# A change to a kernel

A Trainium2 kernel in Tile for eight cores. Each change is traced through the code before it is run; then its result is given, and at the end why.

## The inputs

From the reference program:

~~~python
kernel_name = 'mk_perceiver_d1_seqx_r2_7343de'
~~~

The reference program's inputs, by name, type and shape, before any split over the cores:

~~~text
x: bfloat16 [16, 64, 512]
ctx_1024: bfloat16 [16, 1601, 512]
L0_xattn_Wq: bfloat16 [512, 512]
L0_xattn_bq: bfloat16 [512]
L0_xattn_Wkv: bfloat16 [512, 1024]
L0_xattn_bkv: bfloat16 [1024]
L0_xattn_Wout: bfloat16 [512, 512]
L0_xattn_bout: bfloat16 [512]
L0_attn_Wq: bfloat16 [512, 512]
L0_attn_Wk: bfloat16 [512, 512]
L0_attn_Wv: bfloat16 [512, 512]
L0_attn_Wo: bfloat16 [512, 512]
L0_ffn_w1: bfloat16 [8, 2048, 512]
L0_ffn_w2: bfloat16 [8, 512, 1024]
L0_ffn_router_w: bfloat16 [8, 512]
~~~

## The kernel

This version passes the check below. Parts that the changes do not touch are left out, as marked.

~~~python
import ml_dtypes
import numpy as np
import concourse.bass as bass
from concourse import mybir
BF = mybir.dt.bfloat16
F32 = mybir.dt.float32
AF = mybir.ActivationFunctionType
ALU = mybir.AluOpType
AX = mybir.AxisListType
GROUPS = [list(range(8))]
SCALE = 32 ** -0.5
LC = 1601
NJ = 13
CAP = 256
L_MIN, L_MAX = 1e-18, 1e30
I16 = mybir.dt.int16
I32 = mybir.dt.int32
def input_shard_spec():
    a = ("core_a", "core_b", "hbm")
    return {
        "x": (a, None, None),
        "ctx_1024": (a, None, None),
        "L0_ffn_w1": (a, None, None),
        "L0_ffn_w2": (a, None, None),
    }
# ... lines 26 to 47 left out
def setup(tc, ins, k):
# ... lines 49 to 51 left out
    k.wkv = [w.tile([128, 4, 128, 2], BF, name=f"wkv{g}") for g in range(4)]
    wkvs = ins["L0_xattn_Wkv"].rearrange("(k p) c -> p k c", p=128)
    k.ctxT = []
    for b in range(2):
        row = []
        for c in range(4):
            n = 512 if c < 3 else 80
            if b == 0 and c == 0:
                row.append([k.cx.tile([128, 4, 256], BF, name=f"ctxT0_0{i}") for i in range(2)])
            else:
                row.append(k.cx.tile([128, 4, n], BF, name=f"ctxT{b}_{c}"))
        k.ctxT.append(row)
    def load_ctx(b, c):
        t0, n = (c * 512, 512) if c < 3 else (LC - 80, 80)
        nc.sync.dma_start_transpose(out=k.ctxT[b][c][:], in_=ins["ctx_1024"][b, t0 : t0 + n, :])
    def load_wkv(g):
        eng = nc.scalar if g < 2 else nc.sync
        eng.dma_start(
            out=k.wkv[g][:].rearrange("p k c two -> p k (c two)"), in_=wkvs[:, :, g * 256 : (g + 1) * 256]
        )
    load_wkv(0)
    k.bkvrow = w.tile([1, 512, 2], BF, name="bkvrow")
# ... lines 74 to 79 left out
    k.xbt = w.tile([128, 512], BF, name="xbt")
# ... lines 81 to 83 left out
    cst = w.tile([128, table.shape[1]], BF, name="cst")
    nc.sync.dma_start(out=cst[:], in_=cst_d[:, :])
    def const(n):
        return cst[:, where[n][0] : where[n][1]]
# ... lines 88 to 90 left out
    k.bq = w.tile([1, 512], BF, name="bq")
    nc.sync.dma_start(out=k.bq[:], in_=ins["L0_xattn_bq"].rearrange("(o c) -> o c", o=1))
    k.wq = w.tile([128, 4, 512], BF, name="wq")
# ... lines 94 to 96 left out
    k.x16 = w.tile([64, 2, 512], BF, name="x16")
    nc.sync.dma_start(out=k.x16[:], in_=ins["x"].rearrange("b t c -> t b c"))
    k.rw = w.tile([8, 512], BF, name="rw")
    nc.sync.dma_start(out=k.rw[:], in_=ins["L0_ffn_router_w"][:, :])
    k.bout = w.tile([1, 512], BF, name="bout")
    nc.sync.dma_start(out=k.bout[:], in_=ins["L0_xattn_bout"].rearrange("(o c) -> o c", o=1))
    xh = k.cx.tile([128, 2, 256], BF, name="xh")
# ... lines 104 to 110 left out
    k.xres = k.cx.tile([128, 256], F32, name="xres")
    nc.gpsimd.tensor_tensor(k.xres[:], xh[:, 0, :], xh[:, 1, :], op=ALU.add)
    k.wo = w.tile([128, 4, 512], BF, name="wout")
    nc.sync.dma_start(out=k.wo[:], in_=ins["L0_xattn_Wout"].rearrange("(k p) c -> p k c", p=128))
    eye_d = nc.inline_tensor(np.eye(8).astype(ml_dtypes.bfloat16), name="eye_table")
    k.mine8 = w.tile([128, 8], BF, name="mine8")
# ... lines 117 to 120 left out
    for nm in ("Wk", "Wv", "Wq", "Wo"):
        t = w.tile([128, 4, 512], BF, name="lin" + nm)
# ... lines 123 to 126 left out
    k.w1T = w.tile([128, 4, 2048], BF, name="w1T")
# ... lines 128 to 131 left out
    k.w2T = w.tile([128, 8, 512], BF, name="w2T")
    nc.sync.dma_start_transpose(out=k.w2T[:], in_=ins["L0_ffn_w2"][0])
    k.swap = w.tile([128, 128], F32, name="swap")
    k.wv = w.tile([128, 4, 512], BF, name="wv")
# ... lines 136 to 139 left out
    k.nhalf = w.tile([128, 1], F32, name="nhalf")
    nc.gpsimd.memset(k.nhalf[:], -0.5)
    k.one = w.tile([1, 128], BF, name="one")
    nc.vector.memset(k.one[:], 1.0)
    k.scrap = w.tile([1, 1], F32, name="scrap")
# ... lines 145 to 147 left out
    k.slot = w.tile([128, CAP], I16, name="slot")
    nc.gpsimd.iota(k.slot[:], pattern=[[1, CAP]], base=4096, channel_multiplier=0)
    k.iota = w.tile([128, 513], I16, name="iota")
    nc.gpsimd.iota(k.iota[:], pattern=[[1, 513]], base=0, channel_multiplier=0)
def rstd(tc, k, mv, tag):
    nc = tc.nc
    ve = k.t.tile([128, 2], F32, name="ve_" + tag, tag="ve")
    nc.vector.tensor_scalar(ve[:, 0:1], mv[:, 1:2], 1e-5, None, op0=ALU.add)
    nc.gpsimd.tensor_tensor(ve[:, 1:2], ve[:, 0:1], k.nhalf[:], op=ALU.pow)
    return ve[:, 1:2]
def layernorm(tc, k, src, dst, tag, wait, rest=None):
    nc = tc.nc
    st = k.t.tile([128, 2, nc.vector.BN_STATS_DIM], F32, name="st_" + tag, tag="st")
    nc.vector.bn_stats(st[:, 0, :], src)
    yield wait
    sp = k.psM.tile([128, nc.vector.BN_STATS_DIM], F32, name="stp", tag="c")
    nc.tensor.matmul(sp[:], lhsT=k.swap[:], rhs=st[:, 0, :], start=True, stop=True)
    nc.vector.tensor_copy(st[:, 1, :], sp[:])
    mv = k.t.tile([128, nc.vector.BN_AGGR_DIM], F32, name="mv_" + tag, tag="mv")
# ... lines 167 to 169 left out
    if rest is not None:
        full = k.t.tile([128, 256], F32, name="full", tag="full")
        off = k.t.tile([128, 1], F32, name="off", tag="off")
# ... lines 173 to 176 left out
def transpose2(tc, k, src, name):
    nc = tc.nc
    tp = k.psM.tile([128, 2, 128], BF, name="tp", tag="c")
    for j in range(2):
        nc.tensor.transpose(tp[:, j, :], src[:, j * 128 : (j + 1) * 128], k.ident)
    out = k.t.tile([128, 2, 128], BF, name=name, tag="xT")
    nc.vector.tensor_copy(out[:], tp[:])
    return out
def kt_cols(xT, kt):
    return xT[:, kt % 2, 64 * (kt // 2) : 64 * (kt // 2) + 64]
def queries(tc, k):
    nc = tc.nc
    bp = k.psM.tile([128, 4], F32, name="bqp", tag="c")
# ... lines 190 to 197 left out
    k.bqc = k.w.tile([128, 4], F32, name="bqc")
    nc.vector.tensor_copy(k.bqc[:], bp[:])
    yield
    st = k.w.tile([128, nc.vector.BN_STATS_DIM], F32, name="st_q")
    nc.vector.bn_stats(st[:], k.xbt[:])
    mv = k.t.tile([128, nc.vector.BN_AGGR_DIM], F32, name="mv_q", tag="mv")
    nc.vector.bn_aggr(mv[:], st[:])
    rs = rstd(tc, k, mv, "q")
    xn = k.t.tile([128, 512], BF, name="xn1", tag="xn")
    nc.vector.tensor_scalar(xn[:], k.xbt[:], mv[:, 0:1], rs, op0=ALU.subtract, op1=ALU.mult)
    tp = k.psM.tile([128, 4, 128], BF, name="tpq", tag="c")
    for i in range(4):
        nc.tensor.transpose(tp[:, i, :], xn[:, i * 128 : (i + 1) * 128], k.ident)
    k.xnT = k.w.tile([128, 4, 128], BF, name="xn1T")
    nc.vector.tensor_copy(k.xnT[:], tp[:])
    yield
    k.QT = k.w.tile([128, 4, 2, 64], BF, name="QT")
    qp = k.psM.tile([128, 4, 128], F32, name="qp", tag="c")
# ... lines 216 to 230 left out
def key_bias(tc, k):
    nc = tc.nc
    p = k.psM.tile([128, 4], F32, name="bkp", tag="c")
# ... lines 234 to 241 left out
    k.bk32 = k.w.tile([128, 4], F32, name="bk32")
    nc.vector.tensor_copy(k.bk32[:], p[:])
def value_bias(tc, k):
    nc = tc.nc
    p = k.psM.tile([128, 512], F32, name="bvp", tag="c")
    nc.tensor.matmul(p[:], lhsT=k.one[:], rhs=k.bkvrow[:, :, 1], start=True, stop=True)
    k.bv = k.w.tile([128, 512], BF, name="bv")
    nc.scalar.activation(k.bv[:], p[:], AF.Copy)
def residual(tc, k, b, dst, stop):
    nc = tc.nc
    for i, (l, r) in enumerate(((k.ident[0:64, 0:64], k.x16[:, b, :]), (k.ones[0:1, 0:64], k.bout[:]))):
        for hh in range(2):
            nc.tensor.matmul(
                dst[64 * hh : 64 * hh + 64, :],
                lhsT=l,
                rhs=r[:, hh * 256 : (hh + 1) * 256],
                start=(i == 0),
                stop=(stop and i == 1),
                skip_group_check=True,
            )
def attention(tc, k, b, mid=lambda: None):
    nc = tc.nc
    KT, V = k.KT[b], k.V[b]
    spent = [0]
    def cost(ns):
        ns, spent[0] = ns + spent[0], 0
        return ns
    def kproj(c, gs):
        src = k.ctxT[b][c]
        for g in gs:
            p = k.psM.tile([128, 512], F32, name="kp", tag="kv")
            parts = [(p[:], src)] if type(src) is not list else [(p[:, i * 256 : (i + 1) * 256], src[i]) for i in range(2)]
            for dst, part in parts:
                for kt in range(4):
                    nc.tensor.matmul(
                        dst, lhsT=k.wkv[g][:, kt, :, 0], rhs=part[:, kt, :], start=(kt == 0), stop=(kt == 3)
                    )
                    if kt == (1 if len(parts) == 1 else 3) and part is parts[0][1]:
                        yield cost(525)
            nc.scalar.activation(
# ... lines 282 to 284 left out
    def kproj_tail():
        p = k.psM.tile([128, 4, 65], F32, name="kp", tag="kv")
# ... lines 287 to 294 left out
                )
        nc.vector.tensor_tensor(
            KT[:, :, 1536:LC], p[:], k.bk32[:].unsqueeze(2).to_broadcast([128, 4, 65]), op=ALU.add
        )
    def vproj(jt):
        c = jt // 4
        s0, n = ((jt % 4) * 128, 128) if jt < 12 else (15, 65)
        src = k.ctxT[b][c]
        if type(src) is list:
            src, s0 = src[jt // 2], s0 % 256
        p = k.psM.tile([128, 512], F32, name="vp", tag="kv")
        for kt in range(4):
            nc.tensor.matmul(
                p[0:n, :], lhsT=src[:, kt, s0 : s0 + n], rhs=k.wv[:, kt, :], start=(kt == 0), stop=(kt == 3)
            )
            if kt == 1:
                yield cost(525)
        nc.vector.tensor_tensor(V[0:n, jt, :], p[0:n, :], k.bv[0:n, :], op=ALU.add)
    def scores(u):
        jts = [2 * u, 2 * u + 1] if u < 6 else [12]
        n = 128 if u < 6 else 65
        m = len(jts)
        S = k.psA.tile([128, 4, 2, 4, 64], F32, name="S", tag="S")
        for ji, jt in enumerate(jts):
            for g in range(4):
                for r in range(4):
                    nc.tensor.matmul(
                        S[0:n, r, ji, g, :],
                        lhsT=KT[32 * r : 32 * r + 32, g, jt * 128 : jt * 128 + n],
                        rhs=k.QT[32 * r : 32 * r + 32, g, b, :],
                        start=True,
                        stop=True,
                    )
        P = k.pp.tile([128, 4, 2, 4, 64], BF, name="P", tag="P")
        for a in range(m) if b == 1 else (slice(0, m),):
            nc.scalar.activation(P[0:n, :, a], S[0:n, :, a], AF.Exp, scale=SCALE)
        return P, jts, n
    plan = [
        ((0, 1, 2, 3), 0, range(4)),
        ((4,), 1, range(2)),
        ((5,), 1, range(2, 4)),
        ((6, 7), 2, range(2)),
        ((8,), 2, range(2, 4)),
        ((9, 10), 3, ()),
        ((11, 12), 3, ()),
    ]
    OL = None
    Ps, sums = [], []
    for u, (jts, c, gs) in enumerate(plan):
        if u == 0:
            yield from kproj(c, gs)
        for jt in jts:
            yield from vproj(jt)
            yield cost(525)
        if u == 5:
            kproj_tail()
            yield cost(530)
        if u > 0:
            yield from kproj(c, gs)
        spent[0] = 400
        if u == 2:
            OL = k.psA.tile([128, 2, 4, 64], F32, name=f"O{b}", tag="O")
        if u in (2, 4, 6):
            for P, ts, n in Ps:
                for ji, jt in enumerate(ts):
                    pv(k, OL, V, jt, n, P[0:n, :, ji])
                    if b == 1 and u > 2:
                        denominators(k, OL, n, P[0:n, :, ji])
            Ps = []
            spent[0] = 1000
        if u in (3, 5):
            late = 1 if b == 0 else 0
            for a in sums[: len(sums) - late]:
                denominators(k, OL, 128, a)
            sums = sums[len(sums) - late :]
            spent[0] = 600
        P, ts, n = scores(u)
        Ps.append((P, ts, n))
        if u == 6:
            mid()
        elif b == 0 or u < 2:
            a = k.pp.tile([128, 4, 4, 64], BF, name="A", tag="A", bufs=4)
            eng = nc.vector if b == 0 else nc.gpsimd
            eng.tensor_tensor(a[:], P[:, :, 0], P[:, :, 1], op=ALU.add)
            sums.append(a[:])
            if b == 0 and u % 2 == 1:
                a = k.pp.tile([128, 4, 4, 64], BF, name="A", tag="A", bufs=4)
                nc.vector.tensor_tensor(a[:], sums[-2], sums[-1], op=ALU.add)
                sums[-2:] = [a[:]]
    def last():
        P, ts, n = Ps.pop()
        for a in sums:
            denominators(k, OL, 128, a)
        denominators(k, OL, n, P[0:n, :, 0])
        pv(k, OL, V, ts[0], n, P[0:n, :, 0])
        return normalise(tc, k, OL)
    return last
def pv(k, OL, V, jt, n, P):
    for g in range(4):
        for r in range(4):
            h = 4 * g + r
            k.nc.tensor.matmul(
                OL[32 * r : 32 * r + 32, 0, g, :],
                lhsT=V[0:n, jt, 32 * h : 32 * h + 32],
                rhs=P[:, r, g, :],
                start=(jt == 0 and g == 0),
                stop=(jt == 12 and g == 3),
                skip_group_check=True,
            )
def denominators(k, OL, n, P):
    for r in range(4):
        k.nc.tensor.matmul(
            OL[32 * r : 32 * r + 32, 1].rearrange("p g q -> p (g q)"),
            lhsT=k.ones[0:n, 0:32],
            rhs=P[:, r].rearrange("p g q -> p (g q)"),
            start=False,
            stop=False,
            skip_group_check=True,
        )
def normalise(tc, k, OL):
    nc = tc.nc
    ri = k.t.tile([128, 4, 64], F32, name="ri", tag="ri")
    O = k.t.tile([128, 4, 64], F32, name="Os", tag="full")
    OT = k.t.tile([128, 2, 4, 64], BF, name="OT", tag="OT")
    for h in range(2):
        g = slice(2 * h, 2 * h + 2)
        nc.vector.reciprocal(ri[:, g], OL[:, 1, g])
        nc.vector.tensor_tensor(OT[:, 0, g], OL[:, 0, g], ri[:, g], op=ALU.mult)
    nc.vector.tensor_tensor(O[:], OL[:, 0], ri[:], op=ALU.mult)
    nc.vector.tensor_tensor(OT[:, 1], O[:], OT[:, 0], op=ALU.subtract)
    return OT, ri
def softmax_flag(tc, k, ri, dst):
    nc = tc.nc
    sums = k.t.tile([128, 2], F32, name="lsum", tag="lsum")
    scrap = k.t.tile([128, 4, 64], BF, name="lscrap", tag="lscrap")
    minus = k.t.tile([128, 1], F32, name="lminus", tag="lminus")
    nc.vector.memset(minus[:], -1.0)
    nc.scalar.activation(scrap[:], ri[:], AF.Identity, bias=minus[:, 0:1], accum_out=sums[:, 0:1])
    nc.scalar.activation(scrap[:], ri[:], AF.Sign, scale=L_MAX, bias=minus[:, 0:1], accum_out=sums[:, 1:2])
    ok = k.t.tile([128, 2], F32, name="lok", tag="lok")
    nc.vector.tensor_scalar(ok[:, 0:1], sums[:, 0:1], 1 / L_MIN, None, op0=ALU.is_lt)
    nc.vector.scalar_tensor_tensor(ok[:, 1:2], sums[:, 1:2], 255.5, ok[:, 0:1], op0=ALU.is_gt, op1=ALU.mult)
    nc.vector.tensor_scalar(dst, ok[:, 1:2], -1.0, 1.0, op0=ALU.mult, op1=ALU.add)
def featuremap(tc, k, src, dst, shape, tag, alone):
    nc = tc.nc
    mn = k.t.tile(shape, F32, name="fm_mn" + tag, tag="fm_mn" + tag)
    if alone:
        nc.scalar.activation(mn[:], src, AF.Relu, scale=-1.0)
    else:
        nc.vector.tensor_scalar(mn[:], src, 0.0, -1.0, op0=ALU.min, op1=ALU.mult)
    ex = k.t.tile(shape, F32, name="fm_ex" + tag, tag="fm_ex" + tag)
    nc.scalar.activation(ex[:], mn[:], AF.Exp, scale=-1.0)
    nc.vector.scalar_tensor_tensor(dst, src, 0.0, ex[:], op0=ALU.max, op1=ALU.add)
def run(steps):
    while True:
        try:
            next(steps)
        except StopIteration as done:
            return done.value
class Fill:
    def __init__(self, steps):
        self.steps, self.debt, self.result, self.done = steps, 0, None, False
    def take(self, ns):
        self.debt += ns
        while self.debt > 0 and not self.done:
            try:
                self.debt -= next(self.steps)
            except StopIteration as end:
                self.result, self.done = end.value, True
    def finish(self):
        self.take(1e9)
        return self.result
def weave(steps, fill, least=-1e9):
    while True:
        try:
            ns = next(steps)
            fill.debt = max(fill.debt, least)
            fill.take(ns)
        except StopIteration as done:
            return done.value
def chain(tc, k, b, OT, ri, X=None):
    nc = tc.nc
    ps = k.psM
    alone = X is not None
    t2 = "kv" if alone else "c"
    def stage(bank, lhs, rhs, first, n=4):
        for i in range(n):
            for hh in range(2):
                nc.tensor.matmul(
                    bank[64 * hh : 64 * hh + 64, :],
                    lhsT=lhs(i),
                    rhs=rhs[:, i % 4, hh * 256 : (hh + 1) * 256],
                    start=(first and i == 0),
                    stop=(i == n - 1),
                    skip_group_check=True,
                )
    if alone:
        residual(tc, k, b, X, False)
    yield 1500 if alone else 2400
    if alone:
        x1 = X
        stage(X, lambda i: OT[:, i // 4, i % 4, :], k.wo, False, 8)
    else:
        xp = ps.tile([128, 256], F32, name="xp", tag="c")
        if k.xres is None:
            residual(tc, k, b, xp, False)
        stage(xp, lambda i: OT[:, i // 4, i % 4, :], k.wo, k.xres is not None, 8)
        x1 = k.t.tile([128, 256], F32, name="x1", tag="x1")
        if k.xres is None:
            nc.vector.tensor_copy(x1[:], xp[:])
        else:
            nc.vector.tensor_add(x1[:], xp[:], k.xres[:])
    xn = k.t.tile([128, 256], BF, name="xn2", tag="xn")
    yield from layernorm(tc, k, x1[:], xn[:], f"a{b}", 600 if alone else 1600)
    yield 1700 if alone else 2000
    xT = transpose2(tc, k, xn, "xn2T")
    yield 450
    kp = ps.tile([128, 256], F32, name="lkp", tag=t2)
    stage(kp, lambda i: kt_cols(xT, i), k.lin["Wk"], True)
    kf = k.t.tile([128, 256], BF, name="kf", tag="kf")
    featuremap(tc, k, kp[:], kf[:], [128, 256], "k", alone)
    if not alone:
        yield 1300
    vp = ps.tile([128, 256], F32, name="lvp", tag=t2)
    stage(vp, lambda i: kt_cols(xT, i), k.lin["Wv"], True)
    vb = k.vbig[b]
    nc.scalar.activation(vb[:, :, 0:32], vp[:].rearrange("p (h d) -> p h d", d=32), AF.Copy)
    if not alone:
        yield 800
    qp = ps.tile([128, 4, 64], F32, name="lqp", tag="c")
    for g in range(4):
        for kt in range(4):
            nc.tensor.matmul(
                qp[:, g, :],
                lhsT=k.lin["Wq"][:, kt, g * 128 : (g + 1) * 128],
                rhs=kt_cols(xT, kt),
                start=(kt == 0),
                stop=(kt == 3),
            )
    qf = k.t.tile([128, 4, 64], BF, name="qf", tag="qf")
    featuremap(tc, k, qp[:], qf[:], [128, 4, 64], "q", alone)
    yield 400 if alone else 1500
    kvbd = k.t.tile([128, 4, 4, 33], BF, name="kvbd", tag="kvbd")
    hm = k.hm.unsqueeze(1).unsqueeze(3).to_broadcast([128, 2, 4, 33])
    for hh in range(2):
        h0 = 64 * hh
        if not alone and hh == 1:
            yield 500
        kvp = ps.tile([128, 2, 4, 33], F32, name="kvp", tag=t2)
        for j in range(2):
            nc.tensor.matmul(
                kvp[:, j].rearrange("p h d -> p (h d)"),
                lhsT=kf[h0 : h0 + 64, j * 128 : (j + 1) * 128],
                rhs=vb[h0 : h0 + 64, 4 * j : 4 * j + 4, :].rearrange("p h d -> p (h d)"),
                start=True,
                stop=True,
            )
        nc.vector.tensor_tensor(kvbd[:, 2 * hh : 2 * hh + 2], kvp[:], hm, op=ALU.mult)
    yield 900
    npm = ps.tile([128, 2, 4, 33], F32, name="npm", tag=t2)
    for j in range(2):
        for hh in range(2):
            nc.tensor.matmul(
                npm[64 * hh : 64 * hh + 64, j].rearrange("p h d -> p (h d)"),
                lhsT=qf[:, 2 * hh + j, :],
                rhs=kvbd[:, 2 * hh + j].rearrange("p h d -> p (h d)"),
                start=True,
                stop=True,
            )
    rd = k.t.tile([128, 2, 4], F32, name="rd", tag="rd")
    nc.vector.tensor_scalar(rd[:], npm[:, :, :, 32], 1e-6, None, op0=ALU.add)
    nc.vector.reciprocal(rd[:], rd[:])
    at = k.t.tile([128, 256], BF, name="at", tag="at")
    normed = nc.vector.tensor_tensor(
        at[:].rearrange("p (j h d) -> p j h d", j=2, h=4),
        npm[:, :, :, 0:32],
        rd[:].unsqueeze(3).to_broadcast([128, 2, 4, 32]),
        op=ALU.mult,
    )
    pay = k.t.tile([128, 10], BF, name="pay", tag="pay")
    with tc.issue_after(normed.ins):
        softmax_flag(tc, k, ri, pay[:, 8:9])
    yield 1000 if alone else 1700
    aT = transpose2(tc, k, at, "aT")
    yield 450 if alone else 900
    if alone:
        x2 = X
        stage(X, lambda i: kt_cols(aT, i), k.lin["Wo"], False)
    else:
        op = ps.tile([128, 256], F32, name="lop", tag="c")
        stage(op, lambda i: kt_cols(aT, i), k.lin["Wo"], True)
        x2 = k.t.tile([128, 256], F32, name="x2", tag="x2")
        nc.vector.tensor_add(x2[:], op[:], x1[:])
    x3 = k.t.tile([128, 256], BF, name="x3", tag="x3")
    x3r = k.t.tile([128, 256], BF, name="x3r", tag="x3r")
    yield from layernorm(tc, k, x2[:], x3[:], f"f{b}", 600 if alone else 1500, x3r[:])
    if alone:
        nc.scalar.activation(k.x2l[b][:], X[:], AF.Copy)
    else:
        nc.gpsimd.tensor_copy(k.x2l[b][:], x2[:])
    nc.gpsimd.tensor_copy(pay[:, 9:10], k.w2T[:, 7, 511:512])
    yield 2100 if alone else 2000
    tp = ps.tile([128, 2, 2, 128], BF, name="tp3", tag="c")
    for i, part in enumerate((x3, x3r)):
        if i == 1:
            yield 700
        for j in range(2):
            nc.tensor.transpose(tp[:, i, j, :], part[:, j * 128 : (j + 1) * 128], k.ident)
    x3T = k.t.tile([128, 2, 2, 128], BF, name="xn3T", tag="xn3T")
# ... lines 604 to 607 left out
def allgather(tc, k, every, mine, pat):
    with tc.collective(replica_groups=GROUPS, shared_outs=[every], sems=1) as cc:
        (r,) = cc.sems
        inc = cc.remote_dma_broadcast_einops(every, mine, remote_sem=r, repeat=pat)
        cc.wait_inc(r, inc, acquire=[every])
def gather_tokens(tc, k, evx, evm, x3, pay):
    with tc.collective(replica_groups=GROUPS, shared_outs=[evx[:], evm[:]], sems=2) as cc:
        a, m = cc.sems
        pat = "R p f -> S p R f"
        inc_x = cc.remote_dma_broadcast_einops(evx[:], x3[:], remote_sem=a, repeat=pat)
        inc_m = cc.remote_dma_broadcast_einops(evm[:], pay[:], remote_sem=m, repeat=pat)
        cc.wait_inc(a, inc_x, acquire=[evx[:]])
        cc.wait_inc(m, inc_m, acquire=[evm[:]])
def alltoall(tc, k, recv, send, pat):
    with tc.collective(replica_groups=GROUPS, shared_outs=[recv], sems=1) as cc:
        (r,) = cc.sems
        inc = cc.remote_dma_broadcast_einops(recv, send, remote_sem=r, rearrange=pat)
        cc.wait_inc(r, inc, acquire=[recv])
def router(tc, k, xTs, sel):
    nc = tc.nc
    gp = k.psM.tile([128, 8], F32, name="gp", tag="c")
    for hh in range(2):
        for i, xT in enumerate(xTs):
            for kt in range(4):
                nc.tensor.matmul(
                    gp[64 * hh : 64 * hh + 64, :],
                    lhsT=kt_cols(xT, kt),
                    rhs=k.rwT[:, kt, :],
                    start=(i == 0 and kt == 0),
                    stop=(i == len(xTs) - 1 and kt == 3),
                )
    lg = gp
    mx = k.t.tile([128, 8], F32, name="mx", tag="mx")
    nc.vector.max(mx[:], lg[:])
    nc.vector.tensor_scalar(sel, lg[:], mx[:, 1:2], None, op0=ALU.is_ge)
    sh = k.t.tile([128, 8], F32, name="sh", tag="sh")
    nc.vector.tensor_scalar(sh[:], lg[:], mx[:, 0:1], None, op0=ALU.subtract)
    ex = k.t.tile([128, 8], F32, name="rex", tag="rex")
    sm = k.t.tile([128, 1], F32, name="rsm", tag="rsm")
    nc.scalar.activation(ex[:], sh[:], AF.Exp, accum_out=sm[:])
    return sel, ex, sm
def combine_weights(tc, k, b, route):
    nc = tc.nc
    sel, ex, sm = route
    nc.vector.reciprocal(sm[:], sm[:])
    cb = k.t.tile([128, 8], F32, name="cb", tag="cb")
    nc.vector.tensor_tensor(cb[:], sel, ex[:], op=ALU.mult)
    nc.vector.tensor_scalar(cb[:], cb[:], sm[:, 0:1], 0.5, op0=ALU.mult, op1=ALU.mult)
    D = k.D[b]
    for e in range(8):
        nc.gpsimd.tensor_scalar(D[:, e, :], k.id64, cb[:, e : e + 1], None, op0=ALU.mult)
    return D
def positions(tc, k, f, ev):
    nc = tc.nc
    tmp = f.tile([128, 8, 8], BF, name="seltmp", tag="seltmp")
# ... lines 663 to 665 left out
    mn = f.tile([128, 8], F32, name="mine", tag="mine")
    nc.vector.tensor_reduce(mn[:], tmp[:], axis=AX.X, op=ALU.add)
    mb = f.tile([128, 2, 8], BF, name="mineb", tag="mineb")
    nc.vector.tensor_copy(mb[:, 0, :], mn[:])
    inc = f.tile([128, 8], F32, name="minc", tag="minc")
# ... lines 671 to 673 left out
def slots(tc, k, f, mask, ps, tag, half=lambda ins: None):
    nc = tc.nc
    mn, mb, _ = mask
    pp = ps.tile([128, 24], F32, name="posp", tag=tag, bufs=1)
    nc.tensor.matmul(pp[:, 0:8], lhsT=k.tri, rhs=mb[:, 0, :], start=True, stop=False)
    nc.tensor.matmul(pp[:, 0:8], lhsT=k.low, rhs=mb[:, 1, :], start=False, stop=True)
    pos = f.tile([128, 8], F32, name="pos", tag="pos")
    nc.vector.scalar_tensor_tensor(pos[:], mn[:], 4096.0, pp[:, 0:8], op0=ALU.mult, op1=ALU.add)
    oh = f.tile([128, 8, CAP], BF, name="oh", tag="oh", bufs=1)
    for c in range(8):
        made = nc.vector.tensor_scalar(oh[:, c, :], k.slot[:], pos[:, c : c + 1], None, op0=ALU.is_equal)
        if c == 3:
            half(made.ins)
    return oh, made
def token_map(tc, k, f, oh, ps, tag, bufs=2):
    nc = tc.nc
    ns = CAP // 128
    tp = ps.tile([128, ns, 2], F32, name="tokp", tag=tag, bufs=bufs)
# ... lines 692 to 700 left out
    tk = f.tile([128, ns], F32, name="tk", tag="tk")
    nc.vector.tensor_reduce(tk[:], tp[:], axis=AX.X, op=ALU.add)
    oht = f.tile([128, ns, 512], BF, name="oht", tag="oht", bufs=1)
# ... lines 704 to 706 left out
def general_flag(tc, k, f, b, ev, ps, tag):
    nc = tc.nc
    se = f.tile([128, 16], BF, name="flagin", tag="flagin")
    ne = f.tile([128, 8], F32, name="flagn", tag="flagn")
# ... lines 711 to 713 left out
    fp = ps.tile([128, 16], F32, name="flagp", tag=tag, bufs=1)
    nc.tensor.matmul(fp[:], lhsT=k.ones, rhs=se[:], start=True, stop=True)
    fl = f.tile([1, 16], F32, name="flagf", tag="flagf")
    nc.vector.tensor_scalar(fl[:, 0:8], fp[0:1, 0:8], 2.0 * CAP, None, op0=ALU.is_gt)
    nc.vector.tensor_scalar(fl[:, 8:16], fp[0:1, 8:16], 0.0, None, op0=ALU.is_gt)
    nc.vector.tensor_reduce(k.flag[0:1, b : b + 1], fl[:], axis=AX.X, op=ALU.add)
def ffn_gather(tc, k, ev, oh, f, banks, dve=True):
    nc = tc.nc
    xs = f.tile([128, 2, 2, CAP], BF, name="xs", tag="xs", bufs=1)
    gx = [ps.tile([128, 2, CAP], F32, name=f"gx{dh}", tag=tag) for dh, (ps, tag) in enumerate(banks)]
    for dt in range(2):
        for c in range(8):
            for dh in range(2):
                h0 = 64 * dh
                nc.tensor.matmul(
                    gx[dh][:, dt, :],
                    lhsT=ev[h0 : h0 + 64, c, dt * 128 : (dt + 1) * 128],
                    rhs=oh[h0 : h0 + 64, c, :],
                    start=(dt == 0 and c == 0),
                    stop=(dt == 1 and c == 7),
                    skip_group_check=True,
                )
            if c == 7 and not dve:
                for dh in range(2):
                    nc.scalar.activation(xs[:, dh, dt], gx[dh][:, dt], AF.Copy)
# ... lines 739 to 744 left out
def ffn_hidden(tc, k, b, xs):
    nc = tc.nc
    f = k.f2
    y = f.tile([128, 8, CAP], BF, name="y", tag="y", bufs=1)
    for i in range(8):
        gp = k.psF.tile([128, CAP], F32, name="gate", tag="g")
        up = k.psF.tile([128, CAP], F32, name="up", tag="u")
# ... lines 752 to 762 left out
        th = f.tile([128, CAP], BF, name="th", tag="th")
        nc.scalar.activation(th[:], gp[:], AF.Tanh, scale=0.5)
        sg = f.tile([128, CAP], F32, name="sg", tag="sg")
        nc.vector.scalar_tensor_tensor(sg[:], th[:], 1.0, gp[:], op0=ALU.add, op1=ALU.mult)
        if b == 0 and i < 7:
            us = f.tile([128, CAP], F32, name="us", tag="us")
# ... lines 769 to 773 left out
def ffn_out(tc, k, b, y, oht):
# ... lines 775 to 777 left out
    yo = f.tile([128, ns, 512], BF, name="yo", tag="yo", bufs=1)
    for st in range(ns):
        o2 = k.psF.tile([128, 512], F32, name="o2", tag="gu"[st % 2])
# ... lines 781 to 790 left out
    send = k.fy.tile([128, 8, 256], BF, name="ysend", tag="ysend", bufs=1)
    for half in range(2):
        zs = [k.psF.tile([128, 2, 256], F32, name="z", tag="gu"[i]) for i in range(2)]
        for st in range(ns):
            for i in range(2):
                for ci in range(2):
                    c = half * 4 + i * 2 + ci
                    for hh in range(2):
                        nc.tensor.matmul(
                            zs[i][64 * hh : 64 * hh + 64, ci, :],
                            lhsT=oht[:, st, c * 64 : (c + 1) * 64],
                            rhs=yo[:, st, hh * 256 : (hh + 1) * 256],
                            start=(st == 0 and ci == 0),
                            stop=(st == ns - 1 and ci == 1),
                            skip_group_check=True,
                        )
            yield 525
        for i in range(2):
            cp = half * 2 + i
            if i == 0 and b == 1:
                nc.vector.tensor_copy(send[:, cp * 2 : cp * 2 + 2, :], zs[i][:])
            else:
                nc.scalar.activation(send[:, cp * 2 : cp * 2 + 2, :], zs[i][:], AF.Copy)
    return send
def finish(tc, k, b, recv, D, out, ps, tag):
    nc = tc.nc
    fp = ps.tile([128, 256], F32, name="fp", tag=tag, bufs=1)
    for e in range(8):
        for hh in range(2):
            h0 = 64 * hh
            nc.tensor.matmul(
                fp[h0 : h0 + 64, :],
                lhsT=D[h0 : h0 + 64, e, :],
                rhs=recv[h0 : h0 + 64, e, :],
                start=(e == 0),
                stop=(e == 7),
            )
    fin = k.fy.tile([128, 256], BF, name="fin", tag="fin")
    nc.vector.tensor_add(fin[:], fp[:], k.x2l[b][:])
    fe = k.fy.tile([128, 8, 256], BF, name="fe", tag="fe", bufs=1)
    allgather(tc, k, fe[:], fin[:], "R p f -> S p R f")
    ov = out.rearrange("(R b) t (hh f) -> b hh t R f", b=2, hh=2)
    for hh in range(2):
        nc.sync.dma_start(out=ov[b, hh], in_=fe[64 * hh : 64 * hh + 64])
PIECES = ((0, 256), (256, 128), (384, 128))
def ffn_out_split(tc, k, y, oht, recvs, cc):
    nc = tc.nc
    f = k.f2
    yo, send = [], []
    for j, (c0, n) in enumerate(PIECES):
        yo.append(f.tile([128, 2, n], BF, name=f"yo{j}", tag=f"yos{j}", bufs=1))
        send.append(f.tile([128, 8, n // 2], BF, name=f"ysend{j}", tag=f"ysend{j}", bufs=1))
    def second(j, st):
        c0, n = PIECES[j]
        o2 = k.psF.tile([128, n], F32, name="o2", tag="gu"[st])
        for kt in range(8):
            nc.tensor.matmul(
                o2[:],
                lhsT=y[:, kt, st * 128 : (st + 1) * 128],
                rhs=k.w2T[:, kt, c0 : c0 + n],
                start=(kt == 0),
                stop=(kt == 7),
            )
        if st == 0:
            nc.scalar.activation(yo[j][:, st, :], o2[:], AF.Copy)
        else:
            nc.vector.tensor_copy(yo[j][:, st, :], o2[:])
    def scatter(j):
        m = PIECES[j][1] // 2
        z = [k.psF.tile([128, 4, m], F32, name="z", tag="gu"[i]) for i in range(2)]
        for i in range(2):
            for st in range(2):
                for ci in range(4):
                    c = i * 4 + ci
                    for q in range(2):
                        nc.tensor.matmul(
                            z[i][64 * q : 64 * q + 64, ci, :],
                            lhsT=oht[:, st, c * 64 : (c + 1) * 64],
                            rhs=yo[j][:, st, q * m : (q + 1) * m],
                            start=(st == 0 and ci == 0),
                            stop=(st == 1 and ci == 3),
                            skip_group_check=True,
                        )
            if i == 0:
                nc.vector.tensor_copy(send[j][:, 0:4, :], z[i][:])
            else:
                nc.scalar.activation(send[j][:, 4:8, :], z[i][:], AF.Copy)
        inc = cc.remote_dma_broadcast_einops(
            recvs[j][:], send[j][:], remote_sem=cc.sems[j], rearrange="R p S f -> S p R f"
        )
        cc.wait_inc(cc.sems[j], inc, acquire=[recvs[j][:]])
    second(0, 0)
    second(0, 1)
    second(1, 0)
    second(1, 1)
    scatter(0)
    second(2, 0)
    second(2, 1)
    scatter(1)
    scatter(2)
def finish_split(tc, k, b, j, recv, fin, fe, cc):
    nc = tc.nc
    c0, n = PIECES[j]
    r0, c0, m = 64 * (c0 // 256), c0 % 256, n // 2
    for q in range(2):
        h0 = 64 * q
        fp = k.psM.tile([128, m], F32, name="fp", tag="kv")
        for e in range(8):
            nc.tensor.matmul(
                fp[r0 : r0 + 64, :],
                lhsT=k.D[b][h0 : h0 + 64, e, :],
                rhs=recv[h0 : h0 + 64, e, :],
                start=(e == 0),
                stop=(e == 7),
            )
        nc.vector.tensor_add(
            fin[r0 : r0 + 64, q * m : (q + 1) * m],
            fp[r0 : r0 + 64, :],
            k.x2l[b][r0 : r0 + 64, c0 + q * m : c0 + (q + 1) * m],
        )
    every = fe[r0 : r0 + 64]
    sem = cc.sems[len(PIECES) + j]
    inc = cc.remote_dma_broadcast_einops(every, fin[r0 : r0 + 64], remote_sem=sem, repeat="R p f -> S p R f")
    cc.wait_inc(sem, inc, acquire=[every])
def slow_attention(tc, k, b):
    nc = tc.nc
    KT, V = k.KT[b], k.V[b]
    mx = k.sl.tile([64, 16, 4], F32, name="smx", tag="smx")
    for g in range(4):
        for r in range(4):
            for c in range(4):
                n = 512 if c < 3 else 65
                sp = k.psM.tile([64, 512], F32, name="sp", tag="kv")
                nc.tensor.matmul(
                    sp[:, 0:n],
                    lhsT=k.QT[32 * r : 32 * r + 32, g, b, :],
                    rhs=KT[32 * r : 32 * r + 32, g, c * 512 : c * 512 + n],
                    start=True,
                    stop=True,
                )
                nc.vector.reduce_max(mx[:, 4 * g + r, c : c + 1], sp[:, 0:n], axis=AX.X)
    nm = k.sl.tile([64, 16], F32, name="snm", tag="snm")
    nc.vector.reduce_max(nm[:], mx[:], axis=AX.X)
    nc.vector.tensor_scalar(nm[:], nm[:], -1.0, None, op0=ALU.mult)
    hl = k.sl.tile([64, 4, 2, 16], BF, name="shl", tag="shl")
    nc.vector.tensor_copy(hl[:, 0, 0, :], nm[:])
    nc.vector.tensor_tensor(hl[:, 0, 1, :], nm[:], hl[:, 0, 0, :], op=ALU.subtract)
    for i in range(1, 4):
        nc.vector.tensor_copy(hl[:, i], hl[:, 0])
    mt = k.psM.tile([128, 64], BF, name="smt", tag="kv")
    nc.tensor.transpose(mt[:], hl[:].rearrange("q i j h -> q (i j h)"), k.ident[0:64, 0:64])
    mbd = k.sl.tile([128, 4, 64], BF, name="smbd", tag="smbd")
    mts = k.sl.tile([128, 64], BF, name="smts", tag="smts")
    nc.vector.tensor_copy(mts[:], mt[:])
    nc.vector.tensor_tensor(
        mbd[:],
        mts[:].unsqueeze(1).to_broadcast([128, 4, 64]),
        k.selm.unsqueeze(2).to_broadcast([128, 4, 64]),
        op=ALU.mult,
    )
    O = k.psS.tile([128, 2, 4, 64], F32, name="sO", tag="sO")
    for jt in range(NJ):
        n = 128 if jt < 12 else 65
        S = k.psS.tile([128, 4, 512], F32, name="sS", tag="sS")
        for r in range(4):
            nc.tensor.matmul(
                S[0:n, r, 0:256],
                lhsT=k.ones[32 * r : 32 * r + 32, 0:n],
                rhs=mbd[32 * r : 32 * r + 32].rearrange("p g q -> p (g q)"),
                start=True,
                stop=False,
                skip_group_check=True,
            )
        for g in range(4):
            for r in range(4):
                nc.tensor.matmul(
                    S[0:n, r, g * 64 : (g + 1) * 64],
                    lhsT=KT[32 * r : 32 * r + 32, g, jt * 128 : jt * 128 + n],
                    rhs=k.QT[32 * r : 32 * r + 32, g, b, :],
                    start=False,
                    stop=(g == 3),
                    skip_group_check=True,
                )
        P = k.sl.tile([128, 4, 256], BF, name="sP", tag="sP")
        nc.scalar.activation(P[0:n], S[0:n, :, 0:256], AF.Exp, scale=SCALE)
        Ph = P[0:n].rearrange("p r (g q) -> p r g q", g=4)
        pv(k, O, V, jt, n, Ph)
        denominators(k, O, n, Ph)
    return normalise(tc, k, O)
def dense_ffn(tc, k, b, ev):
    nc = tc.nc
    xa = k.sl.tile([128, 2, 2, 8, 64], BF, name="xa", tag="xa")
    for c in range(8):
        tp = k.psM.tile([128, 2, 128], BF, name="dtp", tag="kv")
# ... lines 985 to 989 left out
    y = k.sl.tile([128, 8, 512], BF, name="dy", tag="dy")
    for i in range(8):
        gp = k.psM.tile([128, 512], F32, name="dgate", tag="kv")
        up = k.psS.tile([128, 512], F32, name="dup", tag="sO")
# ... lines 994 to 1002 left out
        th = k.sl.tile([128, 512], BF, name="dth", tag="dth")
        nc.scalar.activation(th[:], gp[:], AF.Tanh, scale=0.5)
        sg = k.sl.tile([128, 512], F32, name="dsg", tag="dsg")
        nc.vector.scalar_tensor_tensor(sg[:], th[:], 1.0, gp[:], op0=ALU.add, op1=ALU.mult)
        nc.vector.tensor_tensor(y[:, i, :], sg[:], up[:], op=ALU.mult)
    send = k.sl.tile([128, 8, 256], BF, name="dsend", tag="dsend")
    for c in range(8):
        o2 = k.psM.tile([128, 256], F32, name="do2", tag="kv")
# ... lines 1011 to 1021 left out
def slow_path(tc, k, out):
    for b in range(2):
        OT, ri = slow_attention(tc, k, b)
        X = k.psS.tile([128, 256], F32, name="sX", tag="sO") if b == 1 else None
        x3, pay, route = run(chain(tc, k, b, OT, ri, X))
        ev = k.sl.tile([128, 8, 256], BF, name="sev", tag="sev")
        evm = k.sl.tile([128, 8, 10], BF, name="sevm", tag="sevm")
        gather_tokens(tc, k, ev, evm, x3, pay)
        D = combine_weights(tc, k, b, route)
        send = dense_ffn(tc, k, b, ev)
        recv = k.sl.tile([128, 8, 256], BF, name="srecv", tag="srecv")
        alltoall(tc, k, recv[:], send[:], "R p S f -> S p R f")
        k.fy = k.sl
        finish(tc, k, b, recv, D, out, k.psM, "c")
def kernel(tc, ins, outs):
    nc = tc.nc
# ... lines 1038 to 1040 left out
    with (
        tc.sbuf_pool(name="w", bufs=1) as w,
        tc.sbuf_pool(name="t", bufs=1) as t,
        tc.psum_pool(name="psM", bufs=1) as psM0,
    ):
        k.w, k.t = w, t
        class PS:
            def tile(self, shape, dt, name, tag, bufs=None):
                return psM0.tile(shape, dt, name=name, tag=tag, bufs=2 if tag == "kv" else 1)
        k.psM = PS()
        k.x2l = [w.tile([128, 256], BF, name=f"x2l{b}") for b in range(2)]
        k.D = [w.tile([128, 8, 64], BF, name=f"D{b}") for b in range(2)]
        k.vbig = [w.tile([128, 8, 33], BF, name=f"vbig{b}") for b in range(2)]
        k.KT = [w.tile([128, 4, LC], BF, name=f"KT{b}") for b in range(2)]
        k.V = [w.tile([128, NJ, 512], BF, name=f"V{b}") for b in range(2)]
        k.flag = w.tile([1, 2], F32, name="flag")
        flagi = w.tile([1, 1], I32, name="flagi")
        with tc.sbuf_pool(name="f1", bufs=1) as f1:
            k.f1 = f1
            evs = [f1.tile([128, 8, 256], BF, name=f"ev{b}") for b in range(2)]
            evm = [f1.tile([128, 8, 10], BF, name=f"evm{b}") for b in range(2)]
            with (
                tc.sbuf_pool(name="cx", bufs=1) as cx,
                tc.psum_pool(name="psA", bufs=1) as psA,
                tc.sbuf_pool(name="pp", bufs=2) as pp,
            ):
                k.cx, k.psA, k.pp = cx, psA, pp
                setup(tc, ins, k)
                order = tc.manual_schedule(engines={mybir.EngineType.PE})
                with order:
                    warm = psM0.tile([128, 512], F32, name="warm", tag="c")
                    wz = pp.tile([128, 512], BF, name="wz", tag="P")
                    nc.vector.memset(wz[:], 0.0)
                    for i in range(7):
                        nc.tensor.matmul(warm[:], lhsT=wz[:, 0:128], rhs=wz[:], start=True, stop=True)
                    key_bias(tc, k)
                    att0 = attention(tc, k, 0)
                    q = queries(tc, k)
                    for i in range(4):
                        next(att0)
                    value_bias(tc, k)
                    for i in range(6):
                        next(att0)
                    next(q)
                    for i in range(2):
                        next(att0)
                    next(q)
                    for i in range(2):
                        next(att0)
                    run(q)
                    for i in range(6):
                        next(att0)
                    rp = k.psM.tile([128, 4, 8], BF, name="rwp", tag="c")
                    for kt in range(4):
                        nc.tensor.transpose(rp[:, kt, :], k.rw[:, kt * 128 : (kt + 1) * 128], k.ident[0:8, 0:8])
                    k.rwT = w.tile([128, 4, 8], BF, name="rwT")
                    nc.vector.tensor_copy(k.rwT[:], rp[:])
                    for i in range(8):
                        next(att0)
                    last = run(att0)
                    gx0 = []
                    def mid():
                        gx0.append(ffn_gather(tc, k, evs[0], oh0, f1, [(k.psM, "kv"), (k.psM, "kv")], False))
                        for i in range(8):
                            next(gx0[0])
                    att1 = Fill(attention(tc, k, 1, mid))
                    att1.take(1800)
                    OT, ri = last()
                    x3, pay, route = weave(chain(tc, k, 0, OT, ri), att1, 0)
                    gather_tokens(tc, k, evs[0], evm[0], x3, pay)
                    combine_weights(tc, k, 0, route)
                    att1.debt = 0
                    att1.take(900)
                    mask = positions(tc, k, f1, evm[0])
                    with tc.issue_after(mask[2].ins):
                        att1.take(2000)
                    def half(ins):
                        with tc.issue_after(ins):
                            att1.debt = 0
                            att1.take(1000)
                    oh0, made = slots(tc, k, f1, mask, k.psM, "c", half)
                    with tc.issue_after(made.ins):
                        last = att1.finish()
                    OT, ri = last()
            with (
                tc.psum_pool(name="psF", bufs=2, reuse_waits="tile") as psF,
                tc.sbuf_pool(name="fy", bufs=2, reuse_waits="tile") as fy,
            ):
                k.psF, k.fy, k.f2 = psF, fy, fy
                recv0 = fy.tile([128, 8, 256], BF, name="yrecv0", bufs=1)
                rsplit = [
                    fy.tile([128, 8, n // 2], BF, name=f"yrecv1{j}", bufs=1) for j, (_, n) in enumerate(PIECES)
                ]
                def first():
                    xs = yield from gx0[0]
                    y = yield from ffn_hidden(tc, k, 0, xs)
                    oht0 = token_map(tc, k, f1, oh0, psF, "u")
                    yield 500
                    return (yield from ffn_out(tc, k, 0, y, oht0))
                with tc.manual_schedule(engines={mybir.EngineType.PE}):
                    fill = Fill(first())
                    X = psF.tile([128, 256], F32, name="X", tag="f", bufs=1)
                    x3, pay, route = weave(chain(tc, k, 1, OT, ri, X), fill, 0)
                    gather_tokens(tc, k, evs[1], evm[1], x3, pay)
                    combine_weights(tc, k, 1, route)
                    fill.debt = 0
                    fill.take(2600)
                    mask = positions(tc, k, fy, evm[1])
                    oh1, _ = slots(tc, k, fy, mask, k.psM, "c")
                    fill.debt = 0
                    fill.take(700)
                    xs1 = run(ffn_gather(tc, k, evs[1], oh1, fy, [(k.psM, "kv"), (k.psM, "kv")]))
                    send = fill.finish()
                    alltoall(tc, k, recv0[:], send[:], "R p S f -> S p R f")
                    oht1 = token_map(tc, k, fy, oh1, k.psM, "c")
                    hidden = ffn_hidden(tc, k, 1, xs1)
                    for i in range(8):
                        next(hidden)
                    general_flag(tc, k, fy, 0, evm[0], k.psM, "kv")
                    for i in range(8):
                        next(hidden)
                    general_flag(tc, k, fy, 1, evm[1], k.psM, "kv")
                    nc.vector.tensor_tensor(k.flag[:, 0:1], k.flag[:, 0:1], k.flag[:, 1:2], op=ALU.add)
                    nc.vector.tensor_copy(flagi[:], k.flag[:, 0:1])
                    for i in range(6):
                        next(hidden)
                    finish(tc, k, 0, recv0, k.D[0], out, psF, "f")
                    y1 = run(hidden)
                    fins = [fy.tile([128, n], BF, name=f"fin1{j}", bufs=1) for j, (_, n) in enumerate(PIECES)]
                    fes = [evs[0][:, :, c0 % 256 : c0 % 256 + n] for c0, n in PIECES]
                    ov = out.rearrange("(R b) t c -> b t R c", b=2)[1]
                    bufs = [a[:] for a in rsplit] + [evs[0][:]]
                    with tc.collective(replica_groups=GROUPS, shared_outs=bufs, sems=2 * len(PIECES)) as cc:
                        ffn_out_split(tc, k, y1, oht1, rsplit, cc)
                        for j in range(len(PIECES)):
                            finish_split(tc, k, 1, j, rsplit[j], fins[j], fes[j], cc)
                    for j in range(2):
                        eng = nc.scalar if j == 0 else nc.sync
                        eng.dma_start(out=ov[:, :, j * 256 : (j + 1) * 256], in_=evs[0][64 * j : 64 * j + 64])
        flag = nc.values_load(flagi[0:1, 0:1], min_val=0, max_val=64)
        with tc.If(flag > 0):
            with tc.psum_pool(name="psS", bufs=1) as psS0, tc.sbuf_pool(name="sl", bufs=1) as sl0:
                class One:
                    def __init__(self, pool):
                        self.pool = pool
                    def tile(self, shape, dt, name, tag, bufs=None):
                        return self.pool.tile(shape, dt, name=name, tag=tag, bufs=1)
# ... lines 1188 to 1191 left out
~~~

## The check

Each version is built for the chip and then run in the instruction-level simulator with its race detector on. The run must end, and the outputs must be finite and agree with the reference within bounds. A version can fail by a data race, a semaphore race, a deadlock, NaN or inf, wrong values, a read of memory that it has not written, or a refusal by the build. The simulator fills memory that was never written with NaN and refuses most reads of bytes that still belong to an earlier tile. Tile gives a tile its slot at its first write; tiles of one tag take their slots in the order in which the code first writes them, while other ready work may be reordered; a deadlock over slots is found when the kernel is built.

## Change 1, to the kernel above

~~~diff
--- before.py
+++ after.py
@@ -358,12 +358,12 @@
             for P, ts, n in Ps:
                 for ji, jt in enumerate(ts):
                     pv(k, OL, V, jt, n, P[0:n, :, ji])
-                    if b == 1 and u > 2:
+                    if b == 1 and u > 2 and jt > 5:
                         denominators(k, OL, n, P[0:n, :, ji])
             Ps = []
             spent[0] = 1000
         if u in (3, 5):
-            late = 1 if b == 0 else 0
+            late = 1 if b == 0 or u == 3 else 0
             for a in sums[: len(sums) - late]:
                 denominators(k, OL, 128, a)
             sums = sums[len(sums) - late :]
@@ -372,7 +372,7 @@
         Ps.append((P, ts, n))
         if u == 6:
             mid()
-        elif b == 0 or u < 2:
+        elif b == 0 or u < 3:
             a = k.pp.tile([128, 4, 4, 64], BF, name="A", tag="A", bufs=4)
             eng = nc.vector if b == 0 else nc.gpsimd
             eng.tensor_tensor(a[:], P[:, :, 0], P[:, :, 1], op=ALU.add)
@@ -892,22 +892,18 @@
     nc = tc.nc
     c0, n = PIECES[j]
     r0, c0, m = 64 * (c0 // 256), c0 % 256, n // 2
+    fp = k.psM.tile([128, n], F32, name="fp", tag="kv")
     for q in range(2):
         h0 = 64 * q
-        fp = k.psM.tile([128, m], F32, name="fp", tag="kv")
         for e in range(8):
             nc.tensor.matmul(
-                fp[r0 : r0 + 64, :],
+                fp[r0 : r0 + 64, q * m : (q + 1) * m],
                 lhsT=k.D[b][h0 : h0 + 64, e, :],
                 rhs=recv[h0 : h0 + 64, e, :],
                 start=(e == 0),
                 stop=(e == 7),
             )
-        nc.vector.tensor_add(
-            fin[r0 : r0 + 64, q * m : (q + 1) * m],
-            fp[r0 : r0 + 64, :],
-            k.x2l[b][r0 : r0 + 64, c0 + q * m : c0 + (q + 1) * m],
-        )
+    nc.vector.tensor_add(fin[r0 : r0 + 64, :], fp[r0 : r0 + 64, :], k.x2l[b][r0 : r0 + 64, c0 : c0 + n])
     every = fe[r0 : r0 + 64]
     sem = cc.sems[len(PIECES) + j]
     inc = cc.remote_dma_broadcast_einops(every, fin[r0 : r0 + 64], remote_sem=sem, repeat="R p f -> S p R f")
~~~

### Trace

**Step 1, the diff by hunk.**
- Hunk 1a, `attention`: denominators taken straight from P for b=1 now also need `jt > 5`. Touches the `O1` bank (`OL[:, 1]`).
- Hunk 1b: `late` becomes 1 for b=1 at u=3 as well. Touches list `sums`.
- Hunk 1c: b=1 also makes an `A` tile at u=2, on GpSimd. Touches tag `A` (4 slots) and tag `P` (2 slots).
- Hunk 2, `finish_split`: one `fp` of `[128, n]` in tag `kv` replaces two of `[128, m]`. q=0 fills columns 0:m and q=1 fills m:2m. One `tensor_add` replaces two, writing `fin` over n columns.

**Step 2, is every key tile counted once in the b=1 denominators?** Run by hand:
- u=0 and u=1: `sums` becomes [a0, a1], covering jt 0..3.
- u=2: pv of jt 0..3, with no denominators because `u > 2` is false. Scores for jt 4, 5 follow, and a2 is appended.
- u=3: `late` is 1, so a0 and a1 go to `denominators` and [a2] stays. Scores for 6, 7 follow with no A tile.
- u=4: Ps holds u=2 and u=3. pv runs for 4..7; denominators only for 6, 7.
- u=5: `late` is 0, so `sums[:1]` sends a2 (jt 4, 5), leaving `sums[1:] = []`.
- u=6: Ps holds 8..11, all above 5, each counted.
- `last()`: `sums` is empty and jt 12 is counted from P.

Thirteen tiles, each once. For b=0, `late` is 1 and the elif is true, both as before.

**Step 3, does the flag order in the `O1` bank still hold?** `O1` is 2·4·64 fp32, 512 words, one bank. The only `start=True` is at `jt == 0 and g == 0`, once per r, so each quadrant is cleared once at u=2. The first denominators come at u=3 and find clear bits in columns 256..511, so they overwrite; later ones add. a2 at u=5 adds. The stop sits at jt 12, g 3 in `last()`. PE order is program order under `manual_schedule`, so nothing is cleared midway.

**Step 4, can the added A tile starve or deadlock?** First writes to tag `A` in code order: b=0 makes nine (six sums and three pair sums, numbers 0..8), and b=1 makes 9, 10 and now 11. With four slots, tile 11 needs number 7 freed. Number 7 is a5 of b=0, last read by the DVE pair add that makes number 8. Number 8 is read by the denominators in b=0's `last()`. `att1.take(1800)` before it consumes only kproj yields of 525 (four of them), so `last()` precedes every A of b=1 on PE. No slot is held by a later PE instruction.

P of u=2 is read by the GpSimd add and by pv at u=4. `scores(4)` comes after that pv, and the add needs only the two Exp writes. If the add sits behind token-exchange work on GpSimd, that work depends on chain 0's PE instructions, all issued before its `gather_tokens`; a2's denominators at u=5 wait on it but do not feed it. No cycle appears.

**Step 5, is the new add legal and precise enough?** Both inputs and the output are bf16 in SBUF, on all 128 partitions, since u=2 has n=128. It is the same form already used at u=0 and 1 and touches no PSUM. The rounding is one bf16 rounding of a pair sum; b=0 uses quadruple sums. That closes hunk 1.

**Step 6, shapes in hunk 2.** For j=0: c0=0, n=256, m=128, r0=0. For j=1: r0=64, c0=0, n=128, m=64. For j=2: r0=64, c0=128, n=128, m=64. `fp` takes at most 1 KiB per partition, inside one bank. The add reads `fp[r0:r0+64, :]` of width n, `x2l` columns c0:c0+n, and writes `fin1{j}` of width n. All start at the same partition, with one PSUM input. All n columns of these 64 rows are written by the two q passes.

**Step 7, does q=1's start destroy q=0's result?** `start=(e == 0)` at q=1 clears the bits of the whole bank over the two quadrants of r0, but no data. q=0's group stopped at its e=7, so no later accumulation needs the cleared bits. Columns m:2m then begin by overwriting. In issue order the sums are right.

**Step 8, which part of the PE array does each q use?** The operands are
`lhsT=k.D[b][h0 : h0 + 64, e, :]` and `rhs=recv[h0 : h0 + 64, e, :]`, with h0 = 64·q. For q=0 the contraction is on rows 0..63, and for q=1 on rows 64..127: two different row tiles. The output start is r0 for both, so both use the same column tile, the same quadrants and now the same bank.

Before, q=0 and q=1 each had an `fp`, and two live tiles never share a bank. Now the q=0, e=7 matmul (row tile 0) is followed directly by the q=1, e=0 matmul (row tile 64) into that bank, with m=128 or 64 columns.

**Step 9, does something order those two writes?** Both are TensorE instructions, so the dependency between them is queue order only. The Trainium skill's TensorE page says matmuls in distinct row groups run concurrently, starting about 4 ns apart; in-order start and end do not keep their streams apart. The Trainium skill's PSUM page states that different row tiles may not access one bank at the same time, that software must synchronise them, and that such writes into one bank × quadrant raise `PSUM_COLLISION` at four or more columns. Here there are 64 or 128 columns. The `tensor_add` that formerly sat between the passes is gone too, though it never held PE between q=0 and q=1 of one piece; the separate bank kept those two apart.

**Step 10, does the unchanged code avoid the same pattern?**
- `scores` sends row tile 32r to `S[.., r, ..]`, where each r is 512 fp32, a bank of its own.
- `ffn_gather` uses `gx[dh]`, one tile per half.
- `chain` allocates `kvp` anew per hh.
- `finish` has rows h0 write partitions h0, so different quadrants.

None puts two disjoint row tiles into one bank × quadrant; `finish_split` after the change does. The K=64 then K=1 pair in `residual` both start at row 0, so they overlap in rows and cannot run side by side.

**Step 11, tag `kv`.** Three `fp` tiles replace six over two slots, each freed by its own add. The read by DVE waits for both passes, so the reader is ordered. The semaphores of the collective are untouched.

**Step 12, weighing.** The softmax hunk closes in every place traced. `finish_split` leaves two row tiles writing one bank × quadrant with only queue order between them, three times per run. The forecast is a PSUM bank conflict between the q=0 and q=1 matmuls, reported as a race. What remains open is whether the check models row-tile concurrency; if it does not, the values come out right.

Verdict before the run: it fails with a data race (chance of passing: 23 in 100).

### Result

The version failed with a data race.

~~~text
concourse.bass_interp.WorkerRaceCondition: Worker process crashed during simulation: 4 (exit code 1), 5 (exit code 1), 6 (exit code 1), 7 (exit code 1), 8 (exit code 1)
Worker 4 raised bass_rust.PsumBankConflict: PSUM bank conflict (core 3): PE WRITE(fp_2765) and the earlier PE WRITE(fp_2765) both use PSUM bank 2, partitions 0-31, and nothing orders them: the earlier instruction is PE instruction #3608 and engine PE is only synchronized with PE instructions through #3464. PSUM collision: two Tensor Engine matmuls from different row tiles (stationary operands at SBUF partitions 0 and 64, tiling mode 64x64) write the same PSUM bank quadrant (partitions 0-63 and 0-63) without ordering. The PE array runs different row tiles of one tiling mode concurrently; on trn [cut]
Prior Instruction I-2773 :  PE Matmult out=[dt.float32@fp_2765_set:[[256, 64], [1, 128]]] in=[dt.bfloat16@yrecv10_1880_set+896:[[1024, 64], [1, 128]], dt.bfloat16@D1_106_set+448:[[512, 64], [1, 64]]] start_tensor_calc=False stop_tensor_calc=True tile_size=(64, 64) tile_position=(0, 0) ldweights=False  layer=timed_kernel
Current Instruction I-2774 :  PE Matmult out=[dt.float32@fp_2765_set+128:[[256, 64], [1, 128]]] in=[dt.bfloat16@yrecv10_1880_set+65536:[[1024, 64], [1, 128]], dt.bfloat16@D1_106_set+32768:[[512, 64], [1, 64]]] start_tensor_calc=True stop_tensor_calc=False tile_size=(64, 64) tile_position=(64, 0) ldweights=False  layer=timed_kernel
Prior Instruction Traceback:
File "kernel.py", line 1172, in kernel
finish_split(tc, k, 1, j, rsplit[j], fins[j], fes[j], cc)
File "kernel.py", line 899, in finish_split
nc.tensor.matmul(
~~~

## Why change 1 failed

Another version passed the same check. Against the failing version:

~~~diff
--- before.py
+++ after.py
@@ -533,7 +533,7 @@
             )
     qf = k.t.tile([128, 4, 64], BF, name="qf", tag="qf")
     featuremap(tc, k, qp[:], qf[:], [128, 4, 64], "q", alone)
-    yield 400 if alone else 1500
+    yield 400 if alone else 1900
     kvbd = k.t.tile([128, 4, 4, 33], BF, name="kvbd", tag="kvbd")
     hm = k.hm.unsqueeze(1).unsqueeze(3).to_broadcast([128, 2, 4, 33])
     for hh in range(2):
@@ -892,18 +892,22 @@
     nc = tc.nc
     c0, n = PIECES[j]
     r0, c0, m = 64 * (c0 // 256), c0 % 256, n // 2
-    fp = k.psM.tile([128, n], F32, name="fp", tag="kv")
     for q in range(2):
         h0 = 64 * q
+        fp = k.psM.tile([128, m], F32, name="fp", tag="kv")
         for e in range(8):
             nc.tensor.matmul(
-                fp[r0 : r0 + 64, q * m : (q + 1) * m],
+                fp[r0 : r0 + 64, :],
                 lhsT=k.D[b][h0 : h0 + 64, e, :],
                 rhs=recv[h0 : h0 + 64, e, :],
                 start=(e == 0),
                 stop=(e == 7),
             )
-    nc.vector.tensor_add(fin[r0 : r0 + 64, :], fp[r0 : r0 + 64, :], k.x2l[b][r0 : r0 + 64, c0 : c0 + n])
+        nc.vector.tensor_add(
+            fin[r0 : r0 + 64, q * m : (q + 1) * m],
+            fp[r0 : r0 + 64, :],
+            k.x2l[b][r0 : r0 + 64, c0 + q * m : c0 + (q + 1) * m],
+        )
     every = fe[r0 : r0 + 64]
     sem = cc.sems[len(PIECES) + j]
     inc = cc.remote_dma_broadcast_einops(every, fin[r0 : r0 + 64], remote_sem=sem, repeat="R p f -> S p R f")
@@ -1113,7 +1117,7 @@
                     def half(ins):
                         with tc.issue_after(ins):
                             att1.debt = 0
-                            att1.take(1000)
+                            att1.take(600)
                     oh0, made = slots(tc, k, f1, mask, k.psM, "c", half)
                     with tc.issue_after(made.ins):
                         last = att1.finish()
~~~

The cause is in `finish_split`. The change allocates one `fp` of `[128, n]` and lets both passes write `fp[r0 : r0 + 64, q * m : (q + 1) * m]`. The operands start at `h0 = 64 * q`, so q=0 runs on array rows 0-63 and q=1 on rows 64-127, while both outputs start at `r0`.

For j=0 (n=256, m=128), I-2773 is q=0, e=7: its D offset +448 is 7·64, and its position is (0, 0). I-2774 is q=1, e=0, writing at `fp_2765_set+128` from position (64, 0). Both write 128 columns of PSUM bank 2 in the same quadrants. Disjoint columns do not separate them. Both are PE instructions, so only queue order stands between them, and different row tiles run concurrently.

The deciding rule is in the message and on the Trainium skill's PSUM page: two row tiles of one tiling mode may not write one bank × quadrant without ordering.

In the passing kernel the same operands wrote two live `fp` tiles of the two-slot tag `kv`, hence two banks. A slot is reused only after its `tensor_add` has read it. The repair restores that tile per q and its add, which is a cure. The diff's other two changes, `1900` and `take(600)`, alter only how far `att1` is stepped and do not touch `finish_split`.

The fault also matters on the chip: the PSUM page measures error 1004 for such writes at four or more columns.

The trace in hindsight. The forecast was right. Steps 8 and 9 decided it: step 8 found row tiles 0 and 64 in one bank and quadrant, and step 9 rejected queue order as a separation. The message names exactly that pair, the q=0, e=7 and q=1, e=0 matmuls.

One sentence of step 10 is false: that none of the listed places puts two disjoint row tiles into one bank × quadrant. In chain 0 `t2` is `c`, a tag with one slot, so the two `kvp` tiles use the same bank from row tiles 0 and 64. They are safe because the second can take the slot only after the `tensor_tensor` with `hm` has read the first, which is real ordering. The forecast does not rest on that sentence. The recounts hold: thirteen key tiles each counted once, twelve `A` tiles with number 11 following number 7, four yields of 525, and three `fp` tiles for six.

The result settles the doubt left in step 12: the check does model row-tile concurrency. The passing version's diff leaves the softmax change in place, so its pass agrees with steps 2 to 5 in the simulator. No second fault was named.

To carry over. When a change merges PSUM tiles, compare the start partitions of the stationary operands of all matmuls that now share a bank and quadrant. Different row tiles of one tiling mode need separate banks, separate quadrants or real ordering, even on disjoint columns of one TensorE queue.
